# A change to a kernel

A Trainium2 kernel in raw Bass. Each change is traced through the code before it is run; then its result is given, and at the end why.

## The inputs

From the reference program:

~~~python
kernel_name = 'mk_prb_d1_jaxref_r8_9ae71d'
_drawn_inputs = setup_inputs
def setup_inputs(seed: int=0):
    np.random.seed(seed)
    _w = jnp.asarray
    def _L0_attn_setup():
        import jax, jax.numpy as jnp
        import numpy as np
        IN_DIM = 128
        OUT_DIM = 128
        key = jax.random.key(seed)
        ks = jax.random.split(key, 7)
        B, S = (4, 256)
        x = jax.random.normal(ks[0], (B, S, IN_DIM), dtype=jnp.float32)
        s = 1.0 / np.sqrt(IN_DIM)
        Wk = jax.random.uniform(ks[1], (OUT_DIM, IN_DIM), minval=-s, maxval=s, dtype=jnp.float32)
        Wq = jax.random.uniform(ks[2], (OUT_DIM, IN_DIM), minval=-s, maxval=s, dtype=jnp.float32)
        Wv = jax.random.uniform(ks[3], (OUT_DIM, IN_DIM), minval=-s, maxval=s, dtype=jnp.float32)
        bk = jax.random.uniform(ks[4], (OUT_DIM,), minval=-s, maxval=s, dtype=jnp.float32)
        bq = jax.random.uniform(ks[5], (OUT_DIM,), minval=-s, maxval=s, dtype=jnp.float32)
        bv = jax.random.uniform(ks[6], (OUT_DIM,), minval=-s, maxval=s, dtype=jnp.float32)
        return {'x': x, 'Wk': Wk, 'bk': bk, 'Wq': Wq, 'bq': bq, 'Wv': Wv, 'bv': bv}
    _L0_attn_in = _L0_attn_setup()
    def _L0_ffn_setup():
        import jax, jax.numpy as jnp
        import numpy as np
        D_MODEL = 128
        D_HIDDEN = 512
        NUM_BANKS = 16
        NUM_SELECTED = 2
        key = jax.random.key(seed)
        ks = jax.random.split(key, 7)
        s = 0.02
        return {'tensor': jax.random.normal(ks[0], (4, 128, D_MODEL), dtype=jnp.float32), 'Wr': jax.random.normal(ks[1], (D_MODEL, NUM_BANKS), dtype=jnp.float32) * s, 'br': jnp.zeros((NUM_BANKS,), dtype=jnp.float32), 'W1': jax.random.normal(ks[2], (NUM_BANKS, D_MODEL, D_HIDDEN), dtype=jnp.float32) * s, 'b1': jnp.zeros((NUM_BANKS, D_HIDDEN), dtype=jnp.float32), 'W2': jax.random.normal(ks[3], (NUM_BANKS, D_HIDDEN, D_MODEL), dtype=jnp.float32) * s, 'b2': jnp.zeros((NUM_BANKS, D_MODEL), dtype=jnp.float32)}
    _L0_ffn_in = _L0_ffn_setup()
    _d = {'L0_attn_x': _L0_attn_in['x'], 'L0_attn_Wk': _L0_attn_in['Wk'], 'L0_attn_bk': _L0_attn_in['bk'], 'L0_attn_Wq': _L0_attn_in['Wq'], 'L0_attn_bq': _L0_attn_in['bq'], 'L0_attn_Wv': _L0_attn_in['Wv'], 'L0_attn_bv': _L0_attn_in['bv'], 'L0_ffn_Wr': _L0_ffn_in['Wr'], 'L0_ffn_br': _L0_ffn_in['br'], 'L0_ffn_W1': _L0_ffn_in['W1'], 'L0_ffn_b1': _L0_ffn_in['b1'], 'L0_ffn_W2': _L0_ffn_in['W2'], 'L0_ffn_b2': _L0_ffn_in['b2']}
    _x0 = _d['L0_attn_x']
    _d['L0_attn_x'] = jax.random.normal(jax.random.fold_in(jax.random.key(seed), 1), (2, 1024, 128), dtype=_x0.dtype)
    del _x0
    return _d
def setup_inputs(seed=0):
    import zlib
    import numpy as np
    out = dict(_drawn_inputs(seed))
    spreads = {'L0_ffn_br': (0.0, 0.617), 'L0_ffn_b1': (0.0, 0.8), 'L0_ffn_b2': (0.0, 0.621)}
    factors = {'L0_attn_bk': 64.0,
     'L0_attn_bq': 30.672,
     'L0_ffn_Wr': 3.811,
     'L0_ffn_W1': 7.095,
     'L0_ffn_W2': 5.466,
     'L0_attn_Wq': 3.09}
    for name, (base, spread) in spreads.items():
        noise = np.random.default_rng([zlib.crc32(name.encode()), seed]).standard_normal(out[name].shape)
        drawn = base * np.exp(spread * noise) if base else spread * noise
        out[name] = jnp.asarray(drawn.astype(out[name].dtype))
    for name, factor in factors.items():
        out[name] = (out[name] * factor).astype(out[name].dtype)
    return out
~~~

## The kernel

This version passes the check below. Parts that the changes do not touch are left out, as marked.

~~~python
import itertools
from contextlib import ExitStack
import concourse.bass as bass
from concourse import mybir
ALU = mybir.AluOpType
ACT = mybir.ActivationFunctionType
AX = mybir.AxisListType
F32 = mybir.dt.float32
F16 = mybir.dt.float16
BF16 = mybir.dt.bfloat16
I32 = mybir.dt.int32
U32 = mybir.dt.uint32
P = 128
HUGE = 3.0e38
def attention_and_top2_experts(nc, x, Wk, bk, Wq, bq, Wv, bv, Wr, br, W1, b1, W2, b2, out):
    B, S, D = x.shape
    E = Wr.shape[1]
    HID = W1.shape[2]
    K = 2
    NT = B * S // P
    TB = S // P
    NCH = HID // P
    TILES = K * NT + E - 1
    EPS = 1e-5
    SCALE = float(D) ** -0.5
    G = 4
    NG = NT // G
    TOP = 8
    assert D == P and HID == NCH * P and E <= P
    ROW = D + 2
    TILE_COLS = TILES + 1
    LOST = 1 << 20
    WG = 4
    NW = E // WG
    NHB, NYB, NXS, NPB = 3, 6, 3, 4
    XG = [0, 2, 4, 8, 12, 24, 36, TILES]
    IDS = 12
# ... lines 38 to 44 stand in the diff
    slots_dram = nc.dram_tensor("slots_dram", (E * REGION, ROW), I32).ap()
    pairs_dram = nc.dram_tensor("pairs_dram", (NT * P * K, D), F32).ap()
    with ExitStack() as ctx:
        def sb(name, shape, dt):
            return ctx.enter_context(nc.sbuf_tensor(name, shape, dt))
        def sem(name):
            return ctx.enter_context(nc.semaphore(name))
        xin = sb("xin", [P, NT, D], F32)
        rows = sb("rows", [P, NT, ROW], F32)
        xT = sb("xT", [P, NT * P], F32)
        qT = sb("qT", [P, NT * P], F32)
        kT = sb("kT", [P, NT * P], F32)
        v = sb("v", [P, NT, D], F32)
        w1 = sb("w1", [P, E, HID], F32)
        w1hi = sb("w1hi", [P, E, HID], F16)
        w2 = sb("w2", [P, E, HID], F32)
        probs = sb("probs", [P, 2, S], F32)
        probsT = [sb(f"probsT{n}", [P, 2, G * P], F32) for n in range(2)]
        b2rows = sb("b2rows", [P, G, D], F32)
        dense = sb("dense", [P, NT, DENSE], F32)
        denseT = sb("denseT", [P, NG * P], F32)
        ybuf = sb("ybuf", [P, NYB, D], F32)
        wr = sb("wr", [P, E], F32)
# ... lines 68 to 71 left out
        b1raw = sb("b1raw", [P, NCH, TILES + 1], F32)
        b1t = sb("b1t", [P, NCH, TILES + 1], F32)
        onehot = sb("onehot", [P, TILES + 1], F32)
# ... lines 75 to 83 left out
        tileno_i = sb("tileno_i", [P, 1], I32)
        expert_no = sb("expert_no", [P, E], F32)
        expert_no_i = sb("expert_no_i", [P, E], I32)
        top = sb("top", [P, NT, TOP], F32)
        slotrow = sb("slotrow", [P, K, NT], I32)
        tiles_of = sb("tiles_of", [P, 2, E], F32)
        cum = sb("cum", [P, E], F32)
# ... lines 91 to 98 left out
        row0 = sb("row0", [P, 1], F32)
        rowf = sb("rowf", [P, 2], F32)
        regions = sb("regions", [P, 2, E], F32)
        regions_i = sb("regions_i", [P, 2, E], I32)
        tilerow_i = sb("tilerow_i", [P, 1], I32)
        tilerow = sb("tilerow", [P, 1], F32)
        spread = sb("spread", [P, 2, TILE_COLS], F32)
        erow = sb("erow", [P, 2 * TILE_COLS + E], I32)
        second = sb("second", [P, TILE_COLS], I32)
        pair = sb("pair", [P, TILE_COLS], I32)
        factor_of = sb("factor_of", [P, 1], F32)
        cf = sb("cf", [P, TILE_COLS], F32)
        sumsq = sb("sumsq", [P, E], F32)
        floored = sb("floored", [P, E], F32)
        expo = sb("expo", [P, E], I32)
        expo2 = sb("expo2", [P, E], I32)
        pw = sb("pw", [P, E], I32)
# ... lines 116 to 124 left out
        slots = sb("slots", [P, TILES, ROW], F32)
        slots_i = slots[:, :, :].rearrange("p t c -> p (t c)").bitcast(I32).rearrange("p (t c) -> p t c", t=TILES)
        flat_slots = slots[:, :, :].rearrange("p t c -> p (t c)")
        pairs = flat_slots[:, 0:NT * K * D].rearrange("p (t k d) -> p t k d", k=K, d=D)
        rows_i = rows[:, :, :].rearrange("p t c -> p (t c)").bitcast(I32).rearrange("p (t c) -> p t c", t=NT)
        taken = [0]
        def early(n):
            a = taken[0]
            taken[0] += n
            assert taken[0] <= TILES * ROW
# ... lines 135 to 139 left out
        before = early_f16(P)
# ... lines 141 to 161 left out
        pO = [ctx.enter_context(nc.psum_tensor(f"pO{n}", [P, 512], F32)) for n in range(2)]
# ... lines 163 to 168 left out
        b2_in = sem("b2_in")
# ... lines 170 to 204 left out
        denseT_done = sem("denseT_done")
        denseT_copied = sem("denseT_copied")
        b2_done = sem("b2_done")
# ... lines 208 to 224 left out
        exp_done = sem("exp_done")
        pt_done = sem("pt_done")
        pt_act = sem("pt_act")
        pt_dve = sem("pt_dve")
        rinv_done = sem("rinv_done")
        o_done = sem("o_done")
        o_read = sem("o_read")
        pair_done = sem("pair_done")
        xs_done = sem("xs_done")
        xs_lo = sem("xs_lo")
        l1_done = sem("l1_done")
        relu_done = sem("relu_done")
        l2_done = sem("l2_done")
        y_done = sem("y_done")
        res_done = sem("res_done")
        x_v = x.rearrange("b (t p) d -> p (b t) d", p=P)
        out_v = out.rearrange("b (t p) d -> p (b t) d", p=P)
        pairs_v = pairs_dram.rearrange("(t p k) d -> p t k d", p=P, k=K)
        w1_v = W1.rearrange("e d h -> d e h")
        w2_v = W2.rearrange("e (p c) m -> p e (c m)", p=P)
        block = ctx.enter_context(nc.Block())
        def groups_until(t):
            return sum(-(-(u % TB + 1) // G) for u in range(t))
        def chunk_of(j):
# ... lines 249 to 260 stand in the diff
                sp.dma_start(xin[:, G * g:G * g + G, :], x_v[:, G * g:G * g + G, :]).then_inc(x_in[g], 16)
            load_x(0)
            load_x(1)
            sp.dma_start(wr[:, :], Wr).then_inc(router_in, 16)
            load_x(2)
            sp.dma_start(brb[:, :], br.rearrange("(a e) -> a e", a=1).broadcast_to([P, E])).then_inc(router_in, 16)
            load_x(3)
            for n, w in enumerate((Wq, Wk, Wv)):
                sp.dma_start(wqkv[:, n, :], w).then_inc(proj_in, 16)
            sp.dma_start(bqk[:, 0:1], bq.rearrange("(p a) -> p a", a=1)).then_inc(proj_in, 16)
            sp.dma_start(bqk[:, 1:2], bk.rearrange("(p a) -> p a", a=1)).then_inc(proj_in, 16)
            sp.dma_start(b1rows[0:E, :], b1).then_inc(b1_in, 16)
            for n in range(NW):
                here = slice(WG * n, WG * n + WG)
                sp.dma_start(w1[:, here, :], w1_v[:, here, :]).then_inc(w1_in[n], 16)
            for n in range(NW):
                here = slice(WG * n, WG * n + WG)
                sp.dma_start(w2[:, here, :], w2_v[:, here, :]).then_inc(w2_in[n], 16)
            sp.wait_ge(dense_clear, 1)
            for i in range(G):
                a = DENSE * i
                sp.dma_start(b2rows[a:a + E, i, :], b2).then_inc(b2_in, 16)
                sp.dma_start(b2rows[a + E:a + E + 1, i, :], bv.rearrange("(a d) -> a d", a=1)).then_inc(b2_in, 16)
# ... lines 284 to 291 left out
            for row in rows_from(2 * TILE_COLS, 2 * TILE_COLS + E):
                sp.dma_start(slots_dram[bass.ds(row, P), :], blank.bitcast(I32)).then_inc(blank_sent, 16)
# ... lines 294 to 297 left out
            for j, row in enumerate(rows_from(TILE_COLS, TILE_COLS + TILES)):
                sp.dma_start(slots_i[:, j, :], slots_dram[bass.ds(row, P), :]).then_inc(slots_in[chunk_of(j)], 16)
            for n in range(NYB):
                sp.wait_ge(y_sent[n], 16 * len(range(n, TILES, NYB)))
# ... lines 302 to 309 left out
        def _(pool):
            made = [0]
            def step(ins):
                made[0] += 1
                ins.then_inc(pool_step, 1)
                pool.wait_ge(pool_step, made[0])
# ... lines 316 to 320 left out
            pool.iota(blank.bitcast(I32)[:, D:D + 1], pattern=[[0, 1]], base=LOST,
# ... lines 322 to 346 left out
            for g in range(NG):
                pool.wait_ge(nbias_done, g + 1)
                for t in range(G * g + ACT_NORMS, G * g + G):
                    ins = pool.tensor_scalar(rows[:, t, 0:D], xin[:, t, :], rstd[:, t:t + 1], nbias[:, t:t + 1],
                                             ALU.mult, ALU.add)
# ... lines 352 to 360 left out
            for j in range(TILES):
                if j in XG:
                    pool.wait_ge(pair_done, XG.index(j) + 1)
                pool.wait_ge(y_done, j + 1)
# ... lines 365 to 368 left out
        def _(act):
# ... lines 370 to 383 left out
            def lg_copy(g):
                act.wait_ge(logits_done, g + 1)
                nc.scalar.copy(raw_lg[:, G * g:G * g + G, :],
                               pO[g % 2][:, 0:G * E].rearrange("p (t e) -> p t e", e=E)).then_inc(lg_copied, 1)
# ... lines 388 to 431 left out
            def denseT_copy():
                act.wait_ge(denseT_done, 1)
                nc.scalar.copy(denseT[:, :], pO[0][:, :]).then_inc(denseT_copied, 1)
# ... lines 435 to 438 left out
            def softmax(t):
                n = (t % TB + 1) * P
                act.wait_ge(max_done, t + 1)
                if t >= 2:
                    act.wait_ge(pt_done, groups_until(t - 1))
                nc.scalar.activation(probs[:, t % 2, 0:n], pS[t % 2][:, 0:n], ACT.Exp, bias=negm[:, t:t + 1],
                                     scale=-1.0, accum_out=rsum[:, t:t + 1]).then_inc(exp_done, 1)
            def probsT_copy(t):
                u = groups_until(t)
                n = min(t % TB + 1, G) * P
                act.wait_ge(pt_done, u + 1)
                if t >= 2:
                    act.wait_ge(o_done, t - 1)
                nc.scalar.copy(probsT[t % 2][:, 0, 0:n], pT[0][:, 0:n]).then_inc(pt_act, 1)
            def attention(a, z):
                softmax(a)
                softmax(a + 1)
                probsT_copy(a)
                for t in range(a, z):
                    if t + 1 < z:
                        probsT_copy(t + 1)
                    if t + 2 < z:
                        softmax(t + 2)
                    for e in SQUARES.get(t, ()):
# ... lines 463 to 473 stand in the diff
                if j >= NHB:
                    act.wait_ge(l2_done, j - NHB + 1)
                for c in range(NCH):
                    here = slice(c * P, (c + 1) * P)
                    ins = nc.scalar.activation(hid[:, j % NHB, here], pA(j)[:, here], ACT.Relu, bias=b1t[:, c, j:j + 1])
# ... lines 479 to 485 stand in the diff
            def step(ins):
                made[0] += 1
                ins.then_inc(dve_step, 1)
                dve.wait_ge(dve_step, made[0])
            def moments(g):
                dve.wait_ge(x_in[g], 16)
                for t in range(G * g, G * g + G):
                    ins = dve.bn_stats(stats[:, t, :], xin[:, t, :])
                step(ins)
                for t in range(G * g, G * g + G):
                    ins = dve.bn_aggr(mv[:, t, :], stats[:, t, :])
                ins.then_inc(var_done, 1)
            def inverse_std(g):
                here = slice(G * g, G * g + G)
                dve.wait_ge(std_done, g + 1)
                step(dve.reciprocal(rstd[:, here], std[:, here]))
                dve.scalar_tensor_tensor(out=nbias[:, here], in0=mv[:, here, 0], scalar=-1.0, in1=rstd[:, here],
                                         op0=ALU.mult, op1=ALU.mult).then_inc(nbias_done, 1)
            def choose(g):
                here = slice(G * g, G * g + G)
                tiles = range(G * g, G * g + G)
                dve.wait_ge(lg_copied, g + 1)
                step(dve.tensor_tensor(lg[:, here, :], raw_lg[:, here, :], brb[:, None, :].broadcast_to([P, G, E]),
                                       ALU.add))
# ... lines 510 to 517 left out
                for k in range(K):
                    ins = dve.tensor_tensor(oh[:, k, here, :], expert_no[:, None, :].broadcast_to([P, G, E]),
                                            pickf[:, here, k:k + 1].broadcast_to([P, G, E]), ALU.is_equal)
                step(ins)
                step(dve.tensor_tensor(chosen[:, g, :, :].rearrange("p e t -> p t e"), oh[:, 0, here, :],
                                       oh[:, 1, here, :], ALU.add))
                dve.tensor_tensor_scan(flat(sofar[:, g, :, :]), flat(keep[:, :, :]), flat(chosen[:, g, :, :]), 0.0,
                                       ALU.mult, ALU.add).then_inc(sofar_done, 1)
            def rank(g):
                here = slice(G * g, G * g + G)
                dve.wait_ge(ranks_done, g + 1)
                bank = pO[1 if g == NG - 1 else (g + 1) % 2]
                step(dve.tensor_tensor(base[:, :], bank[:, 0:E], regions[:, 0, :], ALU.add))
                if g == NG - 1:
                    dve.tensor_copy(total[:, :], bank[:, E:2 * E]).then_inc(total_read, 1)
                dve.wait_ge(sofar_done, g + 1)
                step(dve.tensor_tensor(pos[:, here, :], sofar[:, g, :, :].rearrange("p e t -> p t e"),
                                       base[:, None, :].broadcast_to([P, G, E]), ALU.add))
                step(dve.tensor_tensor(at[:, :, here, :], oh[:, :, here, :],
                                       pos[:, None, here, :].broadcast_to([P, K, G, E]), ALU.mult))
                with nc.allow_low_precision(reason="whole numbers"):
                    dve.tensor_reduce(slotrow[:, :, here], at[:, :, here, :], AX.X, ALU.add).then_inc(slotrow_done, 1)
            def flat(a):
                return a.rearrange("p e t -> p (e t)")
            moments(0)
            moments(1)
            inverse_std(0)
            moments(2)
            inverse_std(1)
            moments(3)
            inverse_std(2)
            dve.wait_ge(router_in, 32)
            dve.wait_ge(consts, 1)
            inverse_std(3)
            choose(0)
            rank(0)
            for g in range(1, NG - 1):
# ... lines 555 to 561 stand in the diff
                step(dve.tensor_scalar(tiles_of[:, 0, :], total[:, :], 1.0 / P, 0.5 - 1.0 / (2 * P), ALU.mult, ALU.add))
# ... lines 563 to 569 stand in the diff
                step(dve.tensor_reduce(expertf[:, :], past[:, :], AX.X, ALU.add))
# ... lines 571 to 577 stand in the diff
                                              op0=ALU.mult, op1=ALU.add))
                step(dve.tensor_tensor(row0[:, :], rowf[:, 1:2], limit[:, :], ALU.min))
                dve.tensor_scalar(spread[:, 0, :], ident[:, 0:TILE_COLS], expertf[:, :], None, ALU.mult)
                dve.tensor_scalar(spread[:, 1, :], ident[:, 0:TILE_COLS], row0[:, :], None,
                                  ALU.mult).then_inc(spread_done, 1)
            def rows_of_tiles():
                dve.wait_ge(erow_made, 1)
                dve.tensor_copy(erow[:, 0:2 * TILE_COLS], pO[1][:, 0:2 * TILE_COLS]).then_inc(erow_done, 1)
                dve.tensor_scalar(onehot[:, :], pO[1][:, 0:TILE_COLS], tileno[:, :], None,
# ... lines 587 to 593 stand in the diff
                step(dve.tensor_reduce(exsum[:, :], ex[:, :, :], AX.X, ALU.add))
                step(dve.reciprocal(gate[:, 0, :], exsum[:, :]))
                step(dve.tensor_tensor(gate[:, 1, :], gate[:, 0, :], gap[:, :], ALU.mult))
                for k in range(K):
                    step(dve.tensor_tensor(at[:, k, :, :], oh[:, k, :, :], gate[:, k, :, None].broadcast_to([P, NT, E]),
                                           ALU.mult))
                dve.wait_ge(dense_clear, 1)
                dve.tensor_tensor(dense[:, :, 0:E], at[:, 0, :, :], at[:, 1, :, :], ALU.add).then_inc(gates_done, 1)
            def add_bias(t, g, bank):
                dve.wait_ge(b2_done, g + 1)
                here = slice(G * g, G * g + G)
                dve.wait_ge(o_read, t)
                dve.tensor_tensor(xin[:, here, :], bank[:, :].rearrange("p (t d) -> p t d", t=G), xin[:, here, :],
                                  ALU.add).then_inc(b2_added, 1)
                dve.wait_ge(b2_added, g + 1)
            def factors():
                step(dve.tensor_tensor(ownt[:, :], own[:, :], wscale[:, :], ALU.mult))
                step(dve.tensor_reduce(factor_of[:, :], ownt[:, :], AX.X, ALU.add))
                dve.tensor_scalar(spread[:, 0, :], ident[:, 0:TILE_COLS], factor_of[:, :], None,
                                  ALU.mult).then_inc(factor_done, 1)
# ... lines 614 to 621 stand in the diff
                dve.wait_ge(sums_done, g + 1)
                step(dve.tensor_scalar(floored[:, s], bank[:, s], 2.0 ** -100, None, ALU.max))
                step(dve.tensor_scalar(expo[:, s], floored[:, s].bitcast(I32), 1, None, ALU.logical_shift_right))
                step(dve.tensor_scalar(expo2[:, s], expo[:, s], float(127 << 22), None, ALU.add))
                step(dve.tensor_scalar(pw[:, s], expo2[:, s], 0xFF << 23, None, ALU.bitwise_and))
                dve.tensor_scalar(wscale[:, s].bitcast(I32), pw[:, s], -1.0, float((254 + 13) << 23), ALU.mult,
                                  ALU.add).then_inc(scale_done, 1)
            def low(e):
                dve.wait_ge(whi_done, e + 1)
                dve.wait_ge(scale_done, e // WG + 1)
                dve.scalar_tensor_tensor(out=w1lo[:, 2 * e, :], in0=w1[:, e, :], scalar=wscale[:, e:e + 1],
                                         in1=w1hi[:, e, :], op0=ALU.mult, op1=ALU.subtract).then_inc(wlo_done, 1)
            def row_max(t):
                n = (t % TB + 1) * P
                dve.wait_ge(s_done, t + 1)
                dve.tensor_tensor_reduce(out=pS[t % 2][:, 0:n], in0=pS[t % 2][:, 0:n], in1=causal[:, S - n:],
                                         scale=-SCALE, scalar=HUGE, op0=ALU.add, op1=ALU.min,
                                         accum_out=negm[:, t:t + 1]).then_inc(max_done, 1)
            def probsT_copy(t):
                if t % TB + 1 > G:
                    n = (t % TB + 1 - G) * P
                    dve.wait_ge(pt_done, groups_until(t) + 2)
                    if t >= 2:
                        dve.wait_ge(o_done, t - 1)
                    dve.tensor_copy(probsT[t % 2][:, 1, 0:n], pT[1][:, 0:n]).then_inc(pt_dve, 1)
            def inverse_sum(t):
                dve.wait_ge(exp_done, t + 1)
                dve.reciprocal(rinv[:, t:t + 1], rsum[:, t:t + 1]).then_inc(rinv_done, 1)
            def attended(t):
                dve.wait_ge(rinv_done, t + 1)
                dve.wait_ge(o_done, t + 1)
                dve.scalar_tensor_tensor(out=xin[:, t, :], in0=pO[t % 2][:, 0:D], scalar=rinv[:, t:t + 1],
                                         in1=xin[:, t, :], op0=ALU.mult, op1=ALU.add).then_inc(o_read, 1)
            def attention(a, z):
                row_max(a)
                row_max(a + 1)
                probsT_copy(a)
                for t in range(a, z):
                    if t + 2 < z:
                        row_max(t + 2)
                    inverse_sum(t)
                    if t + 1 < z:
                        probsT_copy(t + 1)
                    if t > a:
# ... lines 666 to 681 stand in the diff
                    if t in BIAS:
                        add_bias(t, BIAS[t], pO[(t + 1) % 2])
# ... lines 684 to 690 stand in the diff
                step(dve.tensor_tensor(second[:, here], slots_i[:, here, D + 1], erow[:, here], ALU.not_equal))
                dve.tensor_tensor(pair[:, here], slots_i[:, here, D], second[:, here],
                                  ALU.bitwise_or).then_inc(pair_done, 1)
            def slot_parts(j):
                dve.wait_ge(xs_done, j + 1)
                if j >= NXS:
                    dve.wait_ge(l1_done, j - NXS + 1)
                step(dve.tensor_copy(xslot[:, j % NXS, 0, :], pT[j % 2][:, 0:D]))
                dve.tensor_tensor(xslot[:, j % NXS, 1, :], pT[j % 2][:, 0:D], xslot[:, j % NXS, 0, :],
                                  ALU.subtract).then_inc(xs_lo, 1)
            def y_of(j):
                dve.wait_ge(l2_done, j + 1)
                if j >= NYB:
                    dve.wait_ge(y_sent[j % NYB], 16 * (j // NYB))
                dve.tensor_scalar(ybuf[:, j % NYB, :], pO[j % 2][:, 0:D], cf[:, j:j + 1], None,
                                  ALU.mult).then_inc(y_done, 1)
            slot_parts(0)
            slot_parts(1)
            pairs_of(0)
            for j in range(TILES):
                if j + 2 < TILES:
                    slot_parts(j + 2)
                if j >= 2:
                    y_of(j - 2)
                if j + 1 in XG[1:-1]:
                    pairs_of(XG.index(j + 1))
                for e in LOW_LATE.get(j, ()):
                    low(e)
            y_of(TILES - 2)
            y_of(TILES - 1)
            def combine(n):
                dve.wait_ge(pairs_in[n], 16)
                for k in range(K):
                    for t in range(TYL * n, TYL * n + TYL):
                        ins = dve.scalar_tensor_tensor(out=xin[:, t, :], in0=pairs[:, t, k, :],
                                                       scalar=gate[:, k, t:t + 1], in1=xin[:, t, :], op0=ALU.mult,
                                                       op1=ALU.add)
# ... lines 728 to 735 stand in the diff
        def _(pe):
            pe.wait_ge(ident_made, 1)
            def keep_busy(n):
                for _ in range(n):
                    pe.matmul(pA(0)[:, 0:P], ident[:, :], ident[:, :], start=True, stop=True)
            def x_transposes(g):
                pe.wait_ge(xn_act, g + 1)
                pe.wait_ge(xn_pool, g + 1)
                if g >= 2:
                    pe.wait_ge(xT_copied, g - 1)
                for i in range(G):
                    ins = pe.transpose(pT[g % 2][:, i * P:(i + 1) * P], rows[:, G * g + i, 0:D], ident[:, :])
                ins.then_inc(xT_done, 1)
            def router(g):
                pe.wait_ge(xT_copied, g + 1)
                if g == NG - 1:
                    pe.wait_ge(slotrow_done, 1)
                for i in range(G):
                    t = G * g + i
                    ins = pe.matmul(pO[g % 2][:, i * E:(i + 1) * E], xT[:, t * P:(t + 1) * P], wr[:, :], start=True,
                                    stop=True)
                ins.then_inc(logits_done, 1)
            def ranks(g):
                pe.wait_ge(sofar_done, g + 1)
                bank = pO[1 if g == NG - 1 else (g + 1) % 2]
# ... lines 761 to 811 left out
            project_qk(7)
            project_v(0)
            project_v(1)
            ranks(2)
            project_v(2)
            project_v(3)
            def tile_rows(bank):
                pe.wait_ge(spread_done, 1)
                pe.matmul(bank[:, 0:2 * TILE_COLS], ones[:, :], spread[:, :, :].rearrange("p n t -> p (n t)"),
                          start=True, stop=True).then_inc(erow_made, 1)
            def hidden_biases(bank):
                pe.wait_ge(b1_in, 16)
                pe.wait_ge(onehot_done, 1)
                for c in range(NCH):
                    ins = pe.matmul(bank[:, c * TILE_COLS:(c + 1) * TILE_COLS], b1rows[0:E, c:HID:NCH], onehot[0:E, :],
                                    start=True, stop=True)
                ins.then_inc(b1_made, 1)
            def dense_transposes(bank):
                pe.wait_ge(gates_done, 1)
                for g in range(NG):
                    ins = pe.transpose(bank[:, g * P:(g + 1) * P],
                                       dense[:, G * g:G * g + G, :].rearrange("p t e -> p (t e)"), ident[:, :])
# ... lines 834 to 839 stand in the diff
                pe.wait_ge(factor_done, 1)
                pe.matmul(bank[:, 0:TILE_COLS], ones[:, :], spread[:, 0, :], start=True, stop=True).then_inc(cf_made, 1)
            def weight_sums(g, bank):
                pe.wait_ge(sq_done, WG * g + WG)
                s = slice(WG * g, WG * g + WG)
                pe.matmul(bank[:, s], ones[:, :], sumsq[:, s], start=True, stop=True).then_inc(sums_done, 1)
            def scores(t):
# ... lines 847 to 854 stand in the diff
                for a in range(0, n, 512):
                    z = min(a + 512, n)
                    ins = pe.matmul(pS[t % 2][:, a:z], qT[:, t * P:(t + 1) * P], kT[:, at + a:at + z],
                                    start=True, stop=True)
                ins.then_inc(s_done, 1)
            def probs_transposes(t):
                pe.wait_ge(exp_done, t + 1)
                if t >= 1:
                    pe.wait_ge(pt_act, t)
# ... lines 864 to 871 stand in the diff
                                           probs[:, t % 2, j * P:(j + 1) * P], ident[:, :])
                    ins.then_inc(pt_done, 1)
            def attend(t):
                i = t % TB
                pe.wait_ge(pt_act, t + 1)
                if i + 1 > G:
# ... lines 878 to 898 stand in the diff
                if t - 1 in BIAS:
                    pe.wait_ge(b2_added, BIAS[t - 1] + 1)
                for j in range(i + 1):
                    ins = pe.matmul(pO[t % 2][:, 0:D], probsT[t % 2][:, j // G, j % G * P:(j % G + 1) * P],
# ... lines 903 to 919 stand in the diff
                if t in BIAS:
                    bias_products(BIAS[t], bank)
            def attend_after(a, z):
                probs_transposes(a)
                if a + 2 < z:
                    scores(a + 2)
                for t in range(a, z):
                    if t + 1 < z:
# ... lines 928 to 939 stand in the diff
                    z = min(j + IDS, TILES)
                    _, got = nc.values_load_multi_w_load_instructions(
                        erow[0:1, j:z], engines=[mybir.EngineType.PE], min_val=0, max_val=E - 1,
                        skip_runtime_bounds_check_because="the numbers of experts are clamped")
                    ids.update(zip(range(j, z), got))
            def slot_transpose(j):
                if j in XG:
# ... lines 947 to 954 stand in the diff
            w1lo_of = w1[:, :, :].rearrange("p e h -> p (e h)").bitcast(F16).rearrange("p (e h) -> p e h", e=E)
            def first_weights(j, c):
                return [w[:, bass.ds(ids[j], 1), c:HID:NCH].rearrange("p a h -> p (a h)") for w in (w1hi, w1lo_of)]
            def second_weights(r, c):
                return w2[:, bass.ds(ids[r], 1), c * P:(c + 1) * P].rearrange("p a h -> p (a h)")
            def addresses(j):
                if j < TILES:
                    load_ids(j)
                    for c in range(NCH):
                        for w in first_weights(j, c):
                            pe.lower_ap(w, for_matmul_weights=True)
                if j >= 2:
                    for c in range(NCH):
                        pe.lower_ap(second_weights(j - 2, c))
            def hidden(j):
                pe.wait_ge(xs_lo, j + 1)
                pe.wait_ge(wlo_done, min(j, E - 1) + 1)
# ... lines 972 to 978 stand in the diff
                    w_hi, w_lo = first_weights(j, c)
                    pe.matmul(to, w_hi, x_hi, start=True, stop=False)
                    pe.matmul(to, w_hi, x_lo, start=False, stop=False)
                    ins = pe.matmul(to, w_lo, x_hi, start=False, stop=True)
                ins.then_inc(l1_done, 1)
            def result(r):
                pe.wait_ge(relu_done, r + 1)
# ... lines 986 to 992 stand in the diff
                ins.then_inc(l2_done, 1)
            slot_transpose(0)
            slot_transpose(1)
            for n in range(NW):
                pe.wait_ge(w2_in[n], 16)
            addresses(0)
            for j in range(TILES):
                hidden(j)
                if j >= 2:
                    result(j - 2)
                if j + 2 < TILES:
                    slot_transpose(j + 2)
                addresses(j + 1)
# ... lines 1006 to 1014 stand in the diff
    import numpy as np
    import concourse.bacc as bacc
    from concourse import mybir as mb
    from concourse.bass_utils import run_bass_kernel_spmd
    nc = bacc.Bacc("TRN2", target_bir_lowering=False, num_devices=1)
    arrays, args = {}, []
    for name in _INS:
        a = np.ascontiguousarray(inputs[name])
        arrays[f"in_{name}"] = a
        args.append(nc.dram_tensor(f"in_{name}", a.shape, mb.dt.from_np(a.dtype), kind="ExternalInput").ap())
    out = nc.dram_tensor("out_0", inputs["L0_attn_x"].shape, F32, kind="ExternalOutput").ap()
    attention_and_top2_experts(nc, *args, out)
    r = run_bass_kernel_spmd(nc, [arrays], core_ids=[0])
    return r.results[0]["out_0"]
~~~

## The check

Each version is built for the chip and then run in the instruction-level simulator with its race detector on. The run must end, and the outputs must be finite and agree with the reference within bounds. A version can fail by a data race, a semaphore race, a deadlock, NaN or inf, wrong values, a read of memory that it has not written, or a refusal by the build. The simulator fills memory that was never written with NaN and refuses most reads of bytes that still belong to an earlier tile.

## Change 1, to the kernel above

~~~diff
--- before.py
+++ after.py
@@ -38,7 +38,6 @@
     NYL = 8
     TYL = NT // NYL
     WARM_UP = 14
-    LATE = 2
     ACT_NORMS = 2
     REGION = B * S + P
     DENSE = 32
@@ -249,12 +248,11 @@
             return [n for n, a in enumerate(XG) if a <= j][-1]
         SQUARES = {0: (6,), 1: (7,), 2: (8,), 3: (9,), 4: (10,), 5: (11,), 6: (12,), 7: (13,), 8: (14,), 9: (15,)}
         SUMS = {1: 0, 3: 1, 6: 2, 10: 3}
-        HIGH = {2: (0,), 3: (1,), 4: (2,), 5: (3,), 6: (4,), 7: (5,), 8: (6,), 9: (7,), 10: (8, 9), 11: (10,), 12: (11,),
-                13: (12,)}
-        HIGH_LATE = {0: (13,), 2: (14,), 4: (15,)}
-        LOW = {3: (0,), 4: (1,), 5: (2,), 6: (3,), 7: (4,), 8: (5,), 9: (6,), 10: (7,), 11: (8,), 12: (9,), 13: (10,)}
-        LOW_LATE = {0: (11,), 1: (12,), 2: (13,), 4: (14,), 6: (15,)}
-        BIAS = {7: 0, 8: 1, 9: 2, 11: 3}
+        BIAS = {9: 0, 11: 1, 12: 2, 14: 3}
+        HIGH = {4: (0,), 6: (1,), 8: (2,), 10: (3,), 12: (4,), 13: (5,)}
+        LOW = {5: (0,), 7: (1,), 9: (2,), 11: (3,), 13: (4,), 14: (5,)}
+        HIGH_LATE = {j: (j + 6,) for j in range(E - 6)}
+        LOW_LATE = {j: (j + 5,) for j in range(1, E - 5)}
         @block.sync
         def _(sp):
             def load_x(g):
@@ -463,11 +461,11 @@
                         squares(e)
                     for e in HIGH.get(t, ()):
                         high(e)
-                    if t == 1:
+                    if t == 2:
                         exponentials()
-                    if t == 5:
+                    if t == 7:
                         denseT_copy()
-            attention(0, NT - LATE)
+            attention(0, NT)
             act.wait_ge(cf_done, 1)
             for j in range(TILES):
                 act.wait_ge(l1_done, j + 1)
@@ -479,7 +477,6 @@
                 ins.then_inc(relu_done, 1)
                 for e in HIGH_LATE.get(j, ()):
                     high(e)
-            attention(NT - LATE, NT)
         @block.vector
         def _(dve):
             made = [0]
@@ -555,7 +552,7 @@
                 choose(g)
                 rank(g)
             choose(NG - 1)
-            def tables():
+            def tiles_of_experts():
                 dve.tensor_tensor(ex[:, :, :], lg[:, :, :], top[:, :, 0:1].broadcast_to([P, NT, E]), ALU.subtract)
                 dve.tensor_tensor(gap[:, :], top[:, :, 1], top[:, :, 0], ALU.subtract).then_inc(gap_done, 1)
                 dve.wait_ge(total_read, 1)
@@ -563,7 +560,8 @@
                 step(dve.tensor_scalar(tiles_of[:, 1, :], tiles_of[:, 0, :], 0.75, float(1 << 23), ALU.max, ALU.add))
                 step(dve.tensor_scalar(tiles_of[:, 0, :], tiles_of[:, 1, :], -float(1 << 23), None, ALU.add))
                 step(dve.tensor_tensor_scan(cum[:, :], ones[:, 0:E], tiles_of[:, 0, :], 0.0, ALU.mult, ALU.add))
-                dve.tensor_tensor(start[:, :], cum[:, :], tiles_of[:, 0, :], ALU.subtract)
+                step(dve.tensor_tensor(start[:, :], cum[:, :], tiles_of[:, 0, :], ALU.subtract))
+            def experts_of_tiles():
                 dve.tensor_tensor(erow[:, 2 * TILE_COLS:2 * TILE_COLS + E], total[:, :], regions[:, 1, :], ALU.add)
                 dve.tensor_scalar(limit[:, :], total[:, E - 1:E], float((E - 1) * REGION), None, ALU.add)
                 step(dve.tensor_scalar(past[:, :], cum[:, :], tileno[:, :], None, ALU.is_le))
@@ -571,7 +569,8 @@
                 step(dve.tensor_scalar(expertf[:, :], expertf[:, :], float(E - 1), None, ALU.min))
                 step(dve.tensor_scalar(own[:, :], expert_no[:, :], expertf[:, :], None, ALU.is_equal))
                 step(dve.tensor_tensor(starts[:, :], own[:, :], start[:, :], ALU.mult))
-                dve.tensor_reduce(row0[:, :], starts[:, :], AX.X, ALU.add)
+                step(dve.tensor_reduce(row0[:, :], starts[:, :], AX.X, ALU.add))
+            def first_rows():
                 step(dve.scalar_tensor_tensor(out=rowf[:, 0:1], in0=expertf[:, :], scalar=float(REGION), in1=tilerow[:, :],
                                               op0=ALU.mult, op1=ALU.add))
                 step(dve.scalar_tensor_tensor(out=rowf[:, 1:2], in0=row0[:, :], scalar=-float(P), in1=rowf[:, 0:1],
@@ -587,7 +586,7 @@
                                   ALU.is_equal).then_inc(onehot_done, 1)
             def bias_table():
                 dve.wait_ge(b1_made, 1)
-                dve.tensor_copy(b1raw[:, :, :], pO[1][:, 0:NCH * TILE_COLS].rearrange("p (c j) -> p c j", c=NCH)
+                dve.tensor_copy(b1raw[:, :, :], pO[0][:, 0:NCH * TILE_COLS].rearrange("p (c j) -> p c j", c=NCH)
                                 ).then_inc(b1_read, 1)
             def gates():
                 dve.wait_ge(ex_done, 1)
@@ -614,8 +613,8 @@
             def factor_tables():
                 dve.wait_ge(cf_made, 1)
                 dve.tensor_tensor(b1t[:, :, :], b1raw[:, :, :],
-                                  pO[1][:, None, 0:TILE_COLS].broadcast_to([P, NCH, TILE_COLS]), ALU.mult)
-                dve.tensor_scalar(cf[:, :].bitcast(I32), pO[1][:, 0:TILE_COLS].bitcast(I32), -1.0, float(254 << 23),
+                                  pO[0][:, None, 0:TILE_COLS].broadcast_to([P, NCH, TILE_COLS]), ALU.mult)
+                dve.tensor_scalar(cf[:, :].bitcast(I32), pO[0][:, 0:TILE_COLS].bitcast(I32), -1.0, float(254 << 23),
                                   ALU.mult, ALU.add).then_inc(cf_done, 1)
             def scales(g, bank):
                 s = slice(WG * g, WG * g + WG)
@@ -666,16 +665,22 @@
                         attended(t - 1)
                     if t == 0:
                         rank(NG - 1)
-                        tables()
+                    if t == 1:
+                        tiles_of_experts()
                     if t == 2:
+                        experts_of_tiles()
+                    if t == 3:
+                        first_rows()
+                    if t == 4:
                         rows_of_tiles()
-                    if t == 4:
+                    if t == 5:
                         bias_table()
+                    if t == 6:
                         gates()
-                    if t == 11:
+                    if t == 12:
                         dve.wait_ge(scale_done, NW)
                         factors()
-                    if t == 12:
+                    if t == 13:
                         factor_tables()
                     if t in SUMS:
                         scales(SUMS[t], pO[(t + 1) % 2])
@@ -684,7 +689,7 @@
                     for e in LOW.get(t, ()):
                         low(e)
                 attended(z - 1)
-            attention(0, NT - LATE)
+            attention(0, NT)
             def pairs_of(n):
                 here = slice(XG[n], XG[n + 1])
                 dve.wait_ge(slots_in[n], 16 * (XG[n + 1] - XG[n]))
@@ -728,8 +733,6 @@
                     if k + 1 < K:
                         step(ins)
                 ins.then_inc(res_done, 1)
-            attention(NT - LATE, NT)
-            dve.wait_ge(o_read, NT)
             for n in range(NYL):
                 combine(n)
         @block.tensor
@@ -834,6 +837,7 @@
                 ins.then_inc(denseT_done, 1)
             def bias_products(g, bank):
                 pe.wait_ge(b2_in, 16 * 2 * G)
+                pe.wait_ge(denseT_copied, 1)
                 pe.matmul(bank[:, :], denseT[:, g * P:(g + 1) * P], b2rows[:, :, :].rearrange("p t d -> p (t d)"),
                           start=True, stop=True).then_inc(b2_done, 1)
             def factor_rows(bank):
@@ -847,8 +851,6 @@
                 n = (t % TB + 1) * P
                 if t >= 2:
                     pe.wait_ge(exp_done, t - 1)
-                if t == NT - LATE:
-                    pe.wait_ge(relu_done, TILES)
                 if t < 2:
                     pe.wait_ge(v_copied, 2 * t + 2)
                 at = t // TB * S
@@ -864,8 +866,6 @@
                     second = sum(u % TB + 1 > G for u in range(t))
                     if second:
                         pe.wait_ge(pt_dve, second)
-                if t == NT - LATE:
-                    pe.wait_ge(xs_lo, TILES)
                 for a in range(0, t % TB + 1, G):
                     for j in range(a, min(a + G, t % TB + 1)):
                         ins = pe.transpose(pT[a // G][:, (j - a) * P:(j - a + 1) * P],
@@ -878,21 +878,19 @@
                     pe.wait_ge(pt_dve, sum(u % TB + 1 > G for u in range(t + 1)))
                 if t >= 2:
                     pe.wait_ge(o_read, t - 1)
-                if t >= NT - LATE:
-                    pe.wait_ge(y_done, TILES)
                 if t == 0:
                     pe.wait_ge(slotrow_done, 2)
                     pe.wait_ge(lg_copied, NG)
                     pe.wait_ge(v_copied, NG)
                 if t == 1:
                     pe.wait_ge(total_read, 1)
-                if t == 3:
+                if t == 5:
                     pe.wait_ge(onehot_done, 1)
-                if t == 5:
+                if t == 6:
                     pe.wait_ge(b1_read, 1)
-                if t == 6:
+                if t == 8:
                     pe.wait_ge(denseT_copied, 1)
-                if t == 13:
+                if t == 14:
                     pe.wait_ge(cf_done, 1)
                 if t - 1 in SUMS:
                     pe.wait_ge(scale_done, SUMS[t - 1] + 1)
@@ -903,17 +901,17 @@
                                     v[:, t // TB * TB + j, :], start=(j == 0), stop=(j == i))
                 ins.then_inc(o_done, 1)
             def carry(t, bank):
-                if t and (t in SUMS or t in BIAS or t in (2, 4, 5, 12)):
+                if t and (t in SUMS or t in BIAS or t in (4, 5, 7, 13)):
                     pe.wait_ge(o_read, t)
                 if t == 0:
                     ranks(NG - 1)
-                if t == 2:
+                if t == 4:
                     tile_rows(bank)
-                if t == 4:
+                if t == 5:
                     hidden_biases(bank)
-                if t == 5:
+                if t == 7:
                     dense_transposes(bank)
-                if t == 12:
+                if t == 13:
                     factor_rows(bank)
                 if t in SUMS:
                     weight_sums(SUMS[t], bank)
@@ -928,12 +926,11 @@
                         probs_transposes(t + 1)
                     if t + 3 < z:
                         scores(t + 3)
-                    if t < NT - LATE:
-                        carry(t, pO[(t + 1) % 2])
+                    carry(t, pO[(t + 1) % 2])
                     attend(t)
             scores(0)
             scores(1)
-            attend_after(0, NT - LATE)
+            attend_after(0, NT)
             ids = {}
             def load_ids(j):
                 if j % IDS == 0:
@@ -947,8 +944,8 @@
                     n = XG.index(j)
                     pe.wait_ge(slots_in[n], 16 * (XG[n + 1] - XG[n]))
                 if j < 2:
-                    pe.wait_ge(pt_act, NT - LATE)
-                    pe.wait_ge(pt_dve, sum(u % TB + 1 > G for u in range(NT - LATE)))
+                    pe.wait_ge(pt_act, NT)
+                    pe.wait_ge(pt_dve, sum(u % TB + 1 > G for u in range(NT)))
                 else:
                     pe.wait_ge(xs_lo, j - 1)
                 pe.transpose(pT[j % 2][:, 0:D], slots[:, j, 0:D], ident[:, :]).then_inc(xs_done, 1)
@@ -972,7 +969,7 @@
                 if j >= NPB:
                     pe.wait_ge(relu_done, j - NPB + 1)
                 else:
-                    pe.wait_ge(exp_done, NT - LATE)
+                    pe.wait_ge(exp_done, NT)
                 x_hi, x_lo = xslot[:, j % NXS, 0, :], xslot[:, j % NXS, 1, :]
                 for c in range(NCH):
                     to = pA(j)[:, c * P:(c + 1) * P]
@@ -986,7 +983,7 @@
                 if r >= 2:
                     pe.wait_ge(y_done, r - 1)
                 else:
-                    pe.wait_ge(o_read, NT - LATE)
+                    pe.wait_ge(o_read, NT)
                 for c in range(NCH):
                     ins = pe.matmul(pO[r % 2][:, 0:D], hid[:, r % NHB, c * P:(c + 1) * P], second_weights(r, c),
                                     start=(c == 0), stop=(c == NCH - 1))
@@ -1006,9 +1003,6 @@
             result(TILES - 2)
             addresses(TILES + 1)
             result(TILES - 1)
-            scores(NT - LATE)
-            scores(NT - LATE + 1)
-            attend_after(NT - LATE, NT)
 _INS = ["L0_attn_x", "L0_attn_Wk", "L0_attn_bk", "L0_attn_Wq", "L0_attn_bq", "L0_attn_Wv", "L0_attn_bv",
         "L0_ffn_Wr", "L0_ffn_br", "L0_ffn_W1", "L0_ffn_b1", "L0_ffn_W2", "L0_ffn_b2"]
 def kernel(**inputs):
~~~

### Trace

1. The diff, in order.
- `LATE` goes.
- The schedule tables change: `BIAS` = 9, 11, 12, 14; `HIGH` and `LOW` cover experts 0–5; the `_LATE` tables cover 6–15.
- ACT: `exponentials` 1→2, `denseT_copy` 5→7, and one `attention(0, NT)`.
- DVE: `tables` splits into `tiles_of_experts`, `experts_of_tiles` and `first_rows` (t=1, 2, 3), with two added `step`s. `rows_of_tiles` moves to 4, `bias_table` to 5 (`pO[0]`), `gates` to 6, `factors` to 12, `factor_tables` to 13 (`pO[0]`). The tail attention and `wait_ge(o_read, NT)` go.
- PE: `bias_products` gains `denseT_copied`; the `LATE` waits go; the `attend` waits and `carry` steps shift; expert entry waits use NT.

2. Constants: NT=16, TB=8, G=4, NG=4, E=16, TILES=47, TILE_COLS=48. At step t `carry` uses `pO[(t+1)%2]`, and `attend(t)` uses `pO[t%2]`. A bank filled by `carry(t)` is next overwritten by `attend(t+1)`, so each needs a reader wait at t+1, and `o_read >= t` before the carry.

3. Carry at t=0, 1, 3. `ranks(3)` uses `pO[1]`; `attend(1)` waits `total_read`, which DVE increments after its read of `bank[:, 0:E]`. Sums 0 at t=1 use `pO[0]` after `o_read` 1; `attend(2)` waits `scale_done` 1. Sums 1 at t=3 use `pO[0]`; `attend(4)` waits `scale_done` 2. At t=2 nothing is carried now. These three are ordered.

4. t=4: `tile_rows` writes `pO[1]`, after `o_read` 4 (`attended(3)` read `pO[1]`) and `spread_done`. DVE reaches `first_rows` at t=3, before it needs anything from carry 4. `rows_of_tiles` reads `pO[1]` at t=4 after `erow_made`, and the onehot read is the later of its two. `attend(5)`, into `pO[1]`, waits `onehot_done`. The DVE queue is strict FIFO by the Trainium skill's TensorE page, and the increment sits on the later instruction.

5. t=5: `hidden_biases` goes to `pO[0]`, after `o_read` 5. It uses 4*48=192 columns, within 512. `bias_table` now reads `pO[0]`, which matches; `attend(6)` waits `b1_read`. t=6: sums 2 go to `pO[1]`, and `attend(7)` waits `scale_done` 3.

6. t=7: four transposes fill `pO[0]`, after `gates_done` (DVE t=6) and `o_read` 7. ACT copies `pO[0]` at its t=7, and `attend(8)` waits `denseT_copied`. Could ACT stall first? Before that copy it runs `probsT_copy(8)` (needs transposes of 8, issued at PE t=7 before the carry, and `o_done` 7 from `attend(6)`) and `softmax(9)` (needs `row_max(9)` at DVE t=7, whose scores were issued at PE t=6). Both are upstream of `attend(8)`, so there is no cycle. `gates` needs `ex_done`: exponentials at ACT t=2 after `gap_done` at DVE t=1.

7. t=9 to 14. Bias 0 goes to `pO[0]` after `o_read` 9, and `attend(10)` waits `b2_added` 1. Sums 3 at 10 use `pO[1]`; `attend(11)` waits `scale_done` 4. Bias 1 at 11 uses `pO[0]`; `attend(12)` waits 2. Bias 2 at 12 uses `pO[1]`; `attend(13)` waits 3. Factor rows at 13 use `pO[0]` after `o_read` 13; `factor_tables` reads `pO[0]`; `attend(14)` waits `cf_done`. Bias 3 at 14 uses `pO[1]`; `attend(15)` waits `b2_added` 4. At 15 nothing is carried. The `carry` guard list plus SUMS and BIAS names every one of these steps.

8. Does `add_bias(14, 3, ...)` disturb tiles 14 and 15, not yet attended? It adds to `xin[:, 12:16, :]` and then DVE waits `b2_added` 4; `attended(14)` and `attended(15)` later add to that result. Addition to the residual commutes. The `o_read >= 14` wait orders it after `attended(13)`.

9. `factors` at t=12 overwrites `spread[:, 0, :]`. Its earlier PE reader, `tile_rows`, signalled `erow_made`, on which DVE waited at t=4. `scale_done` is 4 after DVE t=10, so `wait_ge(scale_done, NW)` passes. `factor_done` precedes DVE's own wait for `cf_made` at t=13.

10. The split tables. Values crossing the seams: `cum` was stepped; `start` is now stepped, so `starts` reads it complete; `row0` is stepped before `first_rows`. `expertf` is stepped. `limit` is written before the stepped `past`, and FIFO completion covers it. `total` was waited through `total_read`. No consumer runs ahead of its producer.

11. High/low for attention: `low(0)` at DVE t=5 needs `high(0)` at ACT t=4; `low(5)` at t=14 needs `high(5)` at ACT t=13. Each ACT step precedes its DVE step, and ACT at step t needs only `row_max(t+2)`, issued early in DVE step t. Sums for experts 4–7 were done at t=3. Squares: sums 1 needs 8 (expert 7 at ACT t=1), sums 2 needs 12 (t=5), sums 3 needs 16 (t=9).

12. Late tables: `HIGH_LATE` j=0..9 gives 6..15, and `LOW_LATE` j=1..10 gives 6..15, in order. `hidden(6)` needs `wlo_done` 7: `low(6)` at DVE j=1, after `slot_parts(3)` (transpose 3 issued at PE j=1) and `high(6)` after relu 0. Middle, `hidden(10)`: `low(10)` at DVE j=5, after `y_of(3)`, whose result is issued at PE j=5. Last, `hidden(15)`: `low(15)` at j=10 after `y_of(8)` from PE j=10. PE is always five trips behind its need, so no cycle forms. `first_weights` may read experts up to j: `tiles_of` is at least 1 for every expert, so tile j belongs to expert j or lower, and `min(j, E-1)+1` covers it.

13. Entry into the experts: `slot_transpose(0)` waits `pt_act` 16 and `pt_dve` 8 (4 per batch), freeing both `pT` banks. `hidden` for j<4 waits `exp_done` 16, freeing the score banks. `result(0)` and `result(1)` wait `o_read` 16. All three match the now complete attention.

14. The removed `dve.wait_ge(o_read, NT)` protected `combine` reading `xin[:, 15, :]`. Now `attended(15)` raises `o_read` 16, PE waits for it in `result(0)`, `l2_done` follows, and DVE waits `l2_done` in `y_of(0)`, long before `combine`. The order holds through that chain.

15. The `early` buffers overlap `slots`; lines 135–161 and the SP waits at 294–297 are left out, so a proxy wait there cannot be checked. The relative order erow, bias table, gates, factors on DVE is kept.

16. No printed line yields a fault. The riskiest access is `attend(14)` into `pO[0]` after the moved factor rows, closed by `if t == 14: pe.wait_ge(cf_done, 1)`; the remaining doubt is the unseen overlay of `slots`. The forecast is a pass.

Verdict before the run: it passes the check (chance of passing: 86 in 100).

### Result

The version passed the check. It also gave the right result on a Trainium2 chip.

## Why change 1 passed

A near version failed with a data race:

~~~text
RaceCondition: Single-core race (core 0)
READ(denseT) without proper synchronization with prior op WRITE(denseT) which is Activation instruction #72, but this READ is only synchronized with Activation instructions through #70.
Prior Instruction I-1136 : ACT TensorCopy wait:S[denseT_done]>=1 out=[dt.float32@denseT_set:[[512, 128], [1, 512]]] in=[dt.float32@pO0_set:[[512, 128], [1, 512]]]  update:S[denseT_copied]++1
[cut]
~~~

From that version to this one:

~~~diff
--- before.py
+++ after.py
@@ -249,5 +249,5 @@
         SQUARES = {0: (6,), 1: (7,), 2: (8,), 3: (9,), 4: (10,), 5: (11,), 6: (12,), 7: (13,), 8: (14,), 9: (15,)}
         SUMS = {1: 0, 3: 1, 6: 2, 10: 3}
-        BIAS = {8: 0, 9: 1, 11: 2, 12: 3}
+        BIAS = {9: 0, 11: 1, 12: 2, 14: 3}
         HIGH = {4: (0,), 6: (1,), 8: (2,), 10: (3,), 12: (4,), 13: (5,)}
         LOW = {5: (0,), 7: (1,), 9: (2,), 11: (3,), 13: (4,), 14: (5,)}
@@ -838,4 +838,5 @@
             def bias_products(g, bank):
                 pe.wait_ge(b2_in, 16 * 2 * G)
+                pe.wait_ge(denseT_copied, 1)
                 pe.matmul(bank[:, :], denseT[:, g * P:(g + 1) * P], b2rows[:, :, :].rearrange("p t d -> p (t d)"),
                           start=True, stop=True).then_inc(b2_done, 1)
~~~

The easiest place to break was the read of `denseT` by `bias_products`. ACT writes it in `denseT_copy()`, now at t=7, so PE must pass `denseT_copied`, or another wait that covers that copy, before the first bias matmul. In `attend_after`, `carry(t, pO[(t + 1) % 2])` precedes `attend(t)`, so `if t == 8: pe.wait_ge(denseT_copied, 1)` protects nothing that `carry(8)` issues.

The near version had `BIAS = {8: 0, ...}` and no wait in `bias_products`, so its bias 0 matmul came before that wait. `carry(8)` waits `o_read` 8, which does not cover the copy. The message names the write, ACT I-1136 with `update:S[denseT_copied]++1`, and a read of `denseT`. The reader's id is cut; `bias_products` is the only printed reader, so the bias 0 matmul is the likely one. Bias 0 went to `pO[1]` there while the copy read `pO[0]`, so no bank reuse ordered the two.

Here `BIAS` starts at 9, after `attend(8)`, and `bias_products` itself has `pe.wait_ge(denseT_copied, 1)`. By the code either closes the race; each alone was not run. Before the change, bias 0 at 7 followed `attend(6)`'s wait. The deciding rule is the skill's architecture page: engines synchronize only through semaphores.

The banks that the other moved carries fill are kept from the next attention product by the reader waits in `attend(t+1)`; `spread`, `combine` and the entry into the experts rest on the waits that steps 9, 13 and 14 name.

The trace in hindsight. The forecast was right, but the trace did not close the deciding read. Step 1 listed "`bias_products` gains `denseT_copied`", yet step 6 used `denseT_copied` only to free `pO[0]`, and step 7 traced the bias banks without the `denseT` operand. Step 16 put the main risk at `attend(14)`.

Step 11 is false in "ACT at step t needs only `row_max(t+2)`": `probsT_copy(t+1)` also waits `pt_done` and, from t=1, `o_done`; `exponentials` follows `gap_done` by the trace's own account; and `denseT_copy` waits `denseT_done`. The order it drew, each `high` before its `low`, still stands.

Step 15 rested on left-out lines; the pass settles for the simulator, and the right chip result for that run, that the overlay of `slots` caused no failure.

To carry over. When a schedule table moves a consumer to another step, compare the producer's semaphore wait with that consumer's place inside the step: a wait in `attend(t)` does not cover a read issued by `carry(t)` just before it. Trace the SBUF operand as well as the output bank.
